# A change to a kernel

A Trainium2 kernel in raw Bass. Each change is traced through the code before it is run; then its result is given, and at the end why.

## The inputs

From the reference program:

~~~python
kernel_name = 'mk_flamingo_gated_d4_seqx_r8_63cf46'
~~~

The reference program's inputs, by name, type and shape:

~~~text
x: float32 [4, 256, 128]
ctx_1024: float32 [4, 1601, 128]
ctxb_2048x8: float32 [4, 1601, 8]
mask_1x1xSxS2_bk1: bool [1, 1, 256, 1601]
g_xattn: float32 [4]
g_ffn: float32 [4]
L0_xattn_Wq: float32 [128, 128]
L0_xattn_bq: float32 [128]
L0_xattn_Wk: float32 [128, 128]
L0_xattn_bk: float32 [128]
L0_xattn_Wv: float32 [128, 128]
L0_xattn_bv: float32 [128]
L0_xattn_Wo: float32 [128, 128]
L0_xattn_bo: float32 [128]
L0_ffn_W_fc: float32 [512, 128]
L0_ffn_ln_w: float32 [512]
L0_ffn_ln_b: float32 [512]
L0_ffn_W_proj: float32 [128, 512]
L1_xattn_q_w: float32 [128, 128]
L1_xattn_q_b: float32 [128]
L1_xattn_k_w: float32 [128, 128]
L1_xattn_k_b: float32 [128]
L1_xattn_v_w: float32 [128, 128]
L1_xattn_v_b: float32 [128]
L1_xattn_kg_w: float32 [128, 128]
L1_xattn_kg_b: float32 [128]
L1_xattn_vg_w: float32 [128, 128]
L1_xattn_vg_b: float32 [128]
L1_xattn_out_w: float32 [128, 128]
L1_xattn_out_b: float32 [128]
L1_xattn_gate: float32 []
L1_ffn_Wr: float32 [128, 8]
L1_ffn_W1: float32 [8, 128, 512]
L1_ffn_b1: float32 [8, 512]
L1_ffn_W2: float32 [8, 512, 128]
L1_ffn_b2: float32 [8, 128]
L2_xattn_wq: float32 [128, 128]
L2_xattn_wk: float32 [128, 128]
L2_xattn_wv: float32 [128, 128]
L2_xattn_wo: float32 [128, 128]
L2_ffn_w_freq_real: float32 [128, 128]
L2_ffn_w_freq_imag: float32 [128, 128]
L2_ffn_bias: float32 [128]
L3_xattn_Wq: float32 [128, 128]
L3_xattn_Wk: float32 [128, 128]
L3_xattn_Wv: float32 [128, 128]
L3_xattn_Wo: float32 [128, 128]
L3_ffn_gate_w: float32 [128, 8]
L3_ffn_gate_b: float32 [8]
L3_ffn_w1: float32 [8, 128, 256]
L3_ffn_b1: float32 [8, 256]
L3_ffn_w2: float32 [8, 256, 128]
L3_ffn_b2: float32 [8, 128]
~~~

## The kernel

This version passes the check below. Parts that the changes do not touch are left out, as marked.

~~~python
from contextlib import ExitStack
import concourse.bass as bass
from concourse import mybir
F32 = mybir.dt.float32
F16 = mybir.dt.float16
U8 = mybir.dt.uint8
ALU = mybir.AluOpType
ACT = mybir.ActivationFunctionType
AX = mybir.AxisListType
P = 128
B, S, D = 4, 256, 128
H, DH = 16, 8
S2 = 1601
TOK = B * S
LAYERS = 4
NT = TOK // P
QT = S // P
HG = 4
UNITS = B * H // HG
PAUSE = 2
PAIRS = HG // 2
R = 32
# ... lines 23 to 31 left out
FULL = S2 // P
TAIL = S2 - FULL * P
KT = FULL + 1
LKT = S // P
VW = D
E1, HID0, HID1, HID3 = 8, 512, 512, 256
def chunk_cols(nk):
    if nk == S2:
        w = S2 // 4
        return [(0, w + 1), (w, w + 1), (2 * w + 1, w), (3 * w + 1, w)]
    return [(0, nk)]
def ring(n, size):
    banks = [f % size for f in range(n)]
    if banks[-1] == banks[0]:
        banks[-1] = banks[-3]
    return banks
class Run:
    def __init__(self, index, layer, nk, mask, before):
# ... lines 50 to 56 stand in the diff
        self.kt = (nk + P - 1) // P
        self.fills = PAIRS * self.kt
        self.c = QT * PAIRS * len(self.chunks)
        self.uses = self.c + 1
        self.banks = ring(2 * self.fills, 3)
        self.u0 = before.u0 + UNITS if before else 0
        self.use0 = before.use0 + UNITS * before.uses if before else 0
        self.fill0 = before.fill0 + UNITS * before.fills if before else 0
        self.step0 = before.step0 + UNITS * before.kt if before else 0
    def step(self, j):
        n = len(self.chunks)
        if self.mask:
            qt, c, i = j // (2 * HG), j // HG % 2, (0, 2, 1, 3)[j % HG]
# ... lines 70 to 75 stand in the diff
        return next(d for d in range(1, 9) if self.banks[f - d] == self.banks[f])
    def use(self, n, k, first=False):
        return self.use0 + (k - (k > self.turn) if first else n * self.uses - 1 + k)
    def slot(self, par, k, first=False):
        return (k - (k > self.turn) if first else par + 1 + k) % 2
    def pieces(self, first=False):
        return [(k, None if k == self.turn else k - (k > self.turn)) for k in range(self.uses) if not (first and k == self.turn)]
def runs():
    out = []
    for layer, nk, mask in ((0, S2, False), (1, S, False), (1, S2, False), (2, S2, False), (3, S2, True)):
        out.append(Run(len(out), layer, nk, mask, out[-1] if out else None))
    return out
RUNS = runs()
LOCAL = 1
IN_DMAS = 16 * (1 + HG) // 2
FREE_SCORE, FREE_EXP, FREE_PT, FREE_PV = 2, 5, 2, 1
FREE_UP, FREE_HID, FREE_ACC, FREE_W = 4, 3, 8, 4
ROUTE_V = [(3, 12, 0), (15, 24, 12)]
SQUARE = [("L0_xattn_Wq", 0), ("L0_xattn_Wk", 0), ("L0_xattn_Wv", 0), ("L0_xattn_Wo", 0),
# ... lines 95 to 97 left out
          ("L3_xattn_Wq", 1), ("L3_xattn_Wk", 1), ("L3_xattn_Wv", 1), ("L3_xattn_Wo", 1)]
SQ = {n: i for i, (n, _) in enumerate(SQUARE)}
# ... lines 100 to 114 left out
NROW = _at
# ... lines 116 to 123 left out
def flamingo(nc, a, out):
    ctx = ExitStack()
    with ctx:
        def sb(name, shape, dt=F32):
            return ctx.enter_context(nc.sbuf_tensor(name, shape, dt))
        def sem(name):
            return ctx.enter_context(nc.semaphore(name))
# ... lines 131 to 135 left out
        wsq = sb("wsq", [P, len(SQUARE), D])
        ident = sb("ident", [P, P])
        ident16 = sb("ident16", [P, P], F16)
        mask_eye = sb("mask_eye", [P, P], F16)
        ones = sb("ones", [P, P])
        rows = sb("rows", [1, NROW])
# ... lines 142 to 144 left out
        ctxT = sb("ctxT", [P, 2, S2])
        k1c = sb("k1c", [P, 2, S2 + 1], F16)
        k2c = sb("k2c", [P, 2, S2 + 1], F16)
        v_all = sb("v_all", [P, B, KT, VW])
        v_loc = sb("v_loc", [P, B, LKT, VW])
        gate = sb("gate", [P, B, KT])
        gate_e = sb("gate_e", [P, B, KT])
        qf = sb("qf", [P, TOK])
        q1c = sb("q1c", [P, TOK], F16)
        q2c = sb("q2c", [P, TOK], F16)
        kp1 = [sb(f"kp1_{i}", [P, S2 + 1], F16) for i in range(2)]
        kp2 = [sb(f"kp2_{i}", [P, S2 + 1], F16) for i in range(2)]
        qp1 = [sb(f"qp1_{i}", [P, HG, S], F16) for i in range(2)]
        qp2 = [sb(f"qp2_{i}", [P, HG, S], F16) for i in range(2)]
        vg = [sb(f"vg_{i}", [P, KT, HG, R]) for i in range(2)]
        early_mem = [sb(f"early_{i}", [P, 2, HG, S]) for i in range(2)]
        pt = [m[:, 0, :, :] for m in early_mem]
        mx = [sb(f"mx_{i}", [P, QT * HG, 4]) for i in range(2)]
# ... lines 163 to 169 stand in the diff
        on_loc = sb("on_loc", [P, NT, D])
        rec = sb("rec", [P, NT, H])
        rec0 = sb("rec0", [P, NT, H])
# ... lines 173 to 207 left out
        early = early_mem[1][:, :, :, :].rearrange("p a b q -> p (a b q)")
        tern = early[:, 0:2 * HID0].rearrange("p (k d) -> p k d", k=2)
        tern_neg = early[:, 2 * HID0:4 * HID0].rearrange("p (k d) -> p k d", k=2)
# ... lines 211 to 216 stand in the diff
            "p (b k d) -> p b k d", b=2, d=D)
        mask8 = kp1[1][:, 0:S2].bitcast(U8).rearrange("p (t n) -> p t n", t=QT)
        wfc_raw = kp1[0][:, 0:2 * HID0].bitcast(F32).rearrange("p (c d) -> p c d", d=D)
        wpr_raw = kp2[0][:, 0:2 * HID0].bitcast(F32)
        gate_in = kp2[1][:, 0:2 * B * KT * 8].bitcast(F32).rearrange("p (b k c) -> p b k c", b=B, k=KT)
        above, tied = [k2c[:, i, 0:2 * NT * E1 * E1].bitcast(F32).rearrange("p (t e j) -> p t e j", t=NT, e=E1)
                       for i in range(2)]
        lk1, lk2 = [xn[:, 4 * i:4 * i + 4, :].rearrange("p t d -> p (t d)").bitcast(F16) for i in range(2)]
        free16 = v_all[:, :, :, :].rearrange("p b k d -> p (b k d)").bitcast(F16)
# ... lines 226 to 232 left out
        acc = on
        ytmp = on_loc
        pa = [ctx.enter_context(nc.psum_tensor(f"score_ring_{i}", [P, 2, 512], F32)) for i in range(2)]
        pe_ = [ctx.enter_context(nc.psum_tensor(f"exp_ring_{i}", [P, 512], F32)) for i in range(3)]
        po = ctx.enter_context(nc.psum_tensor("pv_bank", [P, 512], F32))
        PB = [pa[0][:, 0, :], pa[0][:, 1, :], pa[1][:, 0, :], pa[1][:, 1, :],
              pe_[0][:, :], pe_[1][:, :], pe_[2][:, :], po[:, :]]
        ctxT_d = dram("ctxT_d", [B, P, S2], F32)
        k_d = [dram(f"k_d{r.index}", [UNITS, P, r.nk], F16) for r in RUNS]
        q_d = [dram(f"q_d{l}", [UNITS, P, S], F16) for l in range(4)]
        ld_x, ld_w, ld_wt, ld_cols, ld_rows, ld_mask, ld_gate, ld_misc, ld_fc = [
            sem(n) for n in ("ld_x", "ld_w", "ld_wt", "ld_cols", "ld_rows", "ld_mask", "ld_gate", "ld_misc", "ld_fc")]
        consts = sem("consts")
        dconst = sem("dconst")
        padded0, padded = sem("padded0"), sem("padded")
        w_turned, w_kept = sem("w_turned"), sem("w_kept")
        prep_v = sem("prep_v")
        prep_a = sem("prep_a")
        prep_p = sem("prep_p")
        ctx_t, ctx_e = sem("ctx_t"), sem("ctx_e")
        prep_w, prep_p0, f_ve, f_rs, r_acc = [sem(n) for n in ("prep_w", "prep_p0", "f_ve", "f_rs", "r_acc")]
        ctx_in, ctx_out, c_ld, k_out, in1, in2, m_in, e_w = [
            [sem(f"{n}_{i}") for i in range(2)] for n in ("ctx_in", "ctx_out", "c_ld", "k_out", "in1", "in2", "m_in", "e_w")]
        ln_st, ln_mv, ln_ve, ln_rs, ln_xn, ln_t, ln_xt = [
            sem(n) for n in ("ln_st", "ln_mv", "ln_ve", "ln_rs", "ln_xn", "ln_t", "ln_xt")]
        q_ps, q_f, q_1, q_2, q_out, q_out2 = [sem(n) for n in ("q_ps", "q_f", "q_1", "q_2", "q_out", "q_out2")]
        k_ps, v_ps, k_1, k_2, v_ok = [sem(n) for n in ("k_ps", "v_ps", "k_1", "k_2", "v_ok")]
# ... lines 260 to 265 stand in the diff
            sem(n) for n in ("o_t", "o_rec", "o_inv", "o_n", "o_add", "on_t", "on_e", "y_ps", "y_t", "x_ok")]
        f_up, f_act, f_st0, f_st, f_n, f_t, f_ht, f_dn, f_x = [
            sem(n) for n in ("f_up", "f_act", "f_st0", "f_st", "f_n", "f_t", "f_ht", "f_dn", "f_x")]
# ... lines 269 to 275 stand in the diff
        row = lambda name, n: spread[:, ROW[name or "zero"]:ROW[name or "zero"] + n]
        def ln_at(layer, ffn):
            return 2 * layer + ffn
        @block.sync
        def _(sp):
            sp.dma_start(x[:, :, :], a["x"].rearrange("b (t p) d -> p (b t) d", p=P)).then_inc(ld_x, 16)
            def ctx_load(b):
                if b >= 2:
                    sp.wait_ge(ctx_t, 4 * (b - 1))
                sp.dma_start(ctx_raw[:, b % 2, 0:FULL, :],
                             a["ctx_1024"][b, 0:FULL * P, :].rearrange("(t p) d -> p t d", p=P)
                             ).then_inc(ctx_in[b % 2], 16)
                sp.dma_start(ctx_raw[0:TAIL, b % 2, FULL, :], a["ctx_1024"][b, FULL * P:S2, :]
                             ).then_inc(ctx_in[b % 2], 16)
            ctx_load(0)
            sp.wait_ge(dconst, 3)
# ... lines 292 to 298 left out
            for name, k in ROWS:
                if name != "zero":
                    src = a[name]
                    src = src.rearrange("(a n) -> a n", a=1) if len(src.shape) == 1 else src
                    sp.dma_start(rows[0:1, ROW[name]:ROW[name] + k], src).then_inc(ld_rows, 16)
            ctx_load(1)
            for b in range(B):
                sp.dma_start(gate_in[:, b, 0:FULL, :],
                             a["ctxb_2048x8"][b, 0:FULL * P, :].rearrange("(t p) c -> p t c", p=P)
                             ).then_inc(ld_gate, 16)
                sp.dma_start(gate_in[0:TAIL, b, FULL, :], a["ctxb_2048x8"][b, FULL * P:S2, :]).then_inc(ld_gate, 16)
# ... lines 310 to 317 left out
            def split_rows(dst, b, part):
                v = dst[4 * b:4 * b + 4].rearrange("g (i r) n -> (g i) r n", r=R)
                return v[:, DH * part:DH * part + DH, :]
            def constant_rows(r):
                for b in range(B):
                    sp.dma_start(k_d[r.index][4 * b:4 * b + 4].rearrange("g (i r) n -> (g i) r n", r=R)[:, KQ:R, :],
                                 one16[:, 0:r.nk]).then_inc(padded0, 16)
            def k_prep(r):
                g = r.ctx
                if r.layer == 0:
                    sp.wait_ge(dconst, 4)
                    constant_rows(r)
                    ctx_load(2)
                else:
                    for i in range(2):
                        sp.wait_ge(ctx_out[i], 16 * B // 2)
# ... lines 334 to 339 stand in the diff
                        sp.dma_start(ctxT_d[b], ctxT[:, b % 2, :]).then_inc(ctx_out[b % 2], 16)
                        if b == 0:
                            ctx_load(3)
                    elif b + 2 < B:
                        c_load(r, g, b + 2)
                    k_store(r, g, b)
                    if b == 1:
                        sp.wait_ge(q_out, 16 * (12 + 8 * r.layer))
                        if r.layer:
                            sp.wait_ge(q_out2, 16 * 4 * r.layer)
                        if r.layer == 0:
# ... lines 351 to 357 stand in the diff
                        else:
                            sp.wait_ge(k_out[0], 48 * (B // 2 * g + 1))
                        loads_start(RUNS[LOCAL] if r.layer == 1 else r)
# ... lines 361 to 365 left out
            def k_store(r, g, b):
                n = B * g + b
                sp.wait_ge(k_1, 4 * (n + 1))
                for part in (0, 2):
                    sp.dma_start(split_rows(k_d[r.index], b, part), k1c[:, b % 2, 0:S2]).then_inc(k_out[b % 2], 16)
                sp.wait_ge(k_2, 4 * (n + 1))
                sp.dma_start(split_rows(k_d[r.index], b, 1), k2c[:, b % 2, 0:S2]).then_inc(k_out[b % 2], 16)
            def q_store(l):
                sp.wait_ge(q_2, 2 * (l + 1))
                for b in range(B):
                    for part, src in ((0, q1c), (1, q1c), (2, q2c))[:2 if l else 3]:
                        sp.dma_start(split_rows(q_d[l], b, part), src[:, b * S:b * S + S]).then_inc(q_out, 16)
            def pass1(r, n, par):
                sp.dma_start(kp1[par][:, 0:r.nk], k_d[r.index][n]).then_inc(in1[par], 16)
                for i in range(HG):
                    sp.dma_start(qp1[par][R * i:R * i + KQ, i, :], q_d[r.layer][n, R * i:R * i + KQ, :]
                                 ).then_inc(in1[par], 16)
            def pass2(r, n, par):
                sp.dma_start(kp2[par][:, 0:r.nk], k_d[r.index][n]).then_inc(in2[par], 16)
                for i in range(HG):
                    sp.dma_start(qp2[par][R * i:R * i + KQ, i, :], q_d[r.layer][n, R * i:R * i + KQ, :]
                                 ).then_inc(in2[par], 16)
            def loads_start(r):
                pass1(r, 0, 0)
                pass1(r, 1, 1)
                if r.u0:
                    sp.wait_ge(fill, r.fill0)
                pass2(r, 0, 0)
            def loads(r):
                def maxima(n, par):
                    for h in range(PAIRS):
                        lo = 2 * R * h + KQ
                        sp.dma_start(qp2[par][lo:lo + 1, 2 * h:2 * h + 2, :], ms[par][2 * h:2 * h + 2, :]
                                     ).then_inc(m_in[par], 16)
                def unit(n, par, p1=True, p2=True, first=False):
                    sp.wait_ge(m_ok, r.u0 + n + 1)
                    sp.sem_inc(passed_sp, 1)
                    if p1:
                        pass1(r, n + 2, par)
                    sp.wait_ge(score_free, FREE_SCORE + (r.use(n + 1, r.turn) if p2 else
                                                         r.use0 + UNITS * r.uses - 1) + 1)
                    maxima(n, par)
                    if p2:
                        if not first:
                            sp.wait_ge(fill, r.fill0 + n * r.fills)
# ... lines 411 to 443 left out
            sp.dma_start(out.rearrange("b (t p) d -> p (b t) d", p=P), x[:, :, :]).then_inc(stored, 16)
            sp.wait_ge(stored, 16)
        @block.gpsimd
        def _(pool):
            pool.memset(ident[:, :], 0.0).then_inc(consts, 1)
            pool.memset(ident16[:, :], 0.0).then_inc(consts, 1)
            pool.memset(mask_eye[:, :], 0.0).then_inc(consts, 1)
# ... lines 451 to 466 left out
            def norm(s):
                for m in range(2):
                    half = slice(4 * m, 4 * m + 4)
                    pool.wait_ge(ln_mv, NT * s + 4 * m + 4)
                    pool.tensor_scalar(var_eps[:, half], mv[:, half, 1], LN_EPS, None, ALU.add).then_inc(ln_ve, 1)
                    pool.wait_ge(ln_ve, 2 * s + m + 1)
                    pool.tensor_tensor(rstd[:, half], var_eps[:, half], minus_half[:, half], ALU.pow).then_inc(ln_rs, 1)
            def local_store():
                pool.wait_ge(lk_2, 2)
                for b in range(B):
                    rows_ = k_d[LOCAL][4 * b:4 * b + 4].rearrange("g (i r) n -> (g i) r n", r=R)
# ... lines 478 to 480 left out
            def expert_bias(which, hid, bcol):
                cc = hid // P
                biases = cols[:, COL[bcol]:COL[bcol] + E1 * cc].rearrange("p (e c) -> p e c", c=cc)
                with pool.Fori(0, E1 // 2) as t:
                    for k in range(2):
# ... lines 486 to 488 left out
                        pool.sem_inc(passed_p, 1)
# ... lines 490 to 518 left out
            for l in range(LAYERS):
                norm(ln_at(l, 0))
                if l:
                    pool.wait_ge(q_2, 2 * (l + 1))
                    for b in range(B):
                        pool.dma_start(
                            q_d[l][4 * b:4 * b + 4].rearrange("g (i r) n -> (g i) r n", r=R)[:, 2 * DH:3 * DH, :],
                            q2c[:, b * S:b * S + S]).then_inc(q_out2, 16)
                if l == 1:
                    local_store()
                if l == 0:
                    weights([w for w in enumerate(SQUARE) if w[1][1]])
                    pool.wait_ge(dconst, 4)
# ... lines 532 to 536 left out
                    pool.wait_ge(prep_v, 3)
# ... lines 538 to 540 left out
                if l == 1:
                    pool.wait_ge(o_n, NT * 3)
                    pool.tensor_tensor(on[:, :, :], on[:, :, :], on_loc[:, :, :], ALU.add).then_inc(o_add, 1)
# ... lines 544 to 546 left out
                if l == 0:
                    for m in range(2):
                        half = slice(4 * m, 4 * m + 4)
                        pool.wait_ge(f_st, 4 * (m + 1))
                        pool.tensor_scalar(var_eps[:, half], mv[:, half, 1], LN_EPS, None, ALU.add
                                           ).then_inc(f_ve, 1)
                        pool.wait_ge(f_ve, m + 1)
                        pool.tensor_tensor(rstd[:, half], var_eps[:, half], minus_half[:, half], ALU.pow
                                           ).then_inc(f_rs, 1)
        @block.scalar
        def _(act):
            act.sem_inc(exped, FREE_EXP)
            act.sem_inc(o_ok, FREE_PV)
            act.sem_inc(e_act, FREE_UP)
            act.dma_start(mask8[:, :, :], a["mask_1x1xSxS2_bk1"].rearrange("a b (t p) n -> p (a b t) n", p=P)
                          ).then_inc(ld_mask, 16)
            act.dma_start(wfc_raw[:, :, :], a["L0_ffn_W_fc"].rearrange("(c p) d -> p c d", p=P)).then_inc(ld_fc, 16)
            act.dma_start(wpr_raw[:, :], a["L0_ffn_W_proj"]).then_inc(ld_fc, 16)
            def spread_vectors():
                act.wait_ge(prep_p, 1)
                act.activation(cols[:, :], PB[0][:, 0:NCOL], ACT.Copy).then_inc(prep_a, 1)
                act.wait_ge(prep_p, 2)
                act.activation(spread[:, 0:512], PB[1], ACT.Copy).then_inc(prep_a, 1)
                act.wait_ge(prep_p, 3)
                act.activation(spread[:, 512:NROW], PB[2][:, 0:NROW - 512], ACT.Copy).then_inc(prep_a, 1)
# ... lines 572 to 574 left out
            def weights():
                for m in range(0, len(TURNED), 4):
                    k = min(4, len(TURNED) - m)
# ... lines 578 to 583 stand in the diff
                act.activation(wfcT[:, :], PB[7], ACT.Copy).then_inc(prep_a, 1)
                act.wait_ge(prep_p, 5)
                act.activation(wprT[:, :, :], PB[4].rearrange("p (c d) -> p c d", c=4), ACT.Copy).then_inc(prep_a, 1)
                act.wait_ge(prep_p, 6)
                act.activation(a12[:, :, :], PB[5][:, 0:2 * D].rearrange("p (k d) -> p k d", k=2), ACT.Copy
                               ).then_inc(prep_a, 1)
                act.wait_ge(prep_p, 7)
                act.activation(mfreq[:, :], PB[6][:, 0:D], ACT.Copy, scale=1.0 / D).then_inc(prep_a, 1)
            def ctx_turned(b):
                if b >= 2:
                    act.wait_ge(ctx_out[b % 2], 16 * (b // 2))
                for m in range(4):
                    k = min(4 * P, S2 - m * 4 * P)
                    act.wait_ge(ctx_t, 4 * b + m + 1)
                    act.activation(ctxT[:, b % 2, m * 4 * P:m * 4 * P + k], PB[4 + m][:, 0:k], ACT.Copy
                                   ).then_inc(ctx_e, 1)
            def normT(s):
                for m in range(2):
                    act.wait_ge(ln_t, 2 * s + m + 1)
                    act.activation(xnT[:, m * 512:m * 512 + 512], PB[m], ACT.Copy).then_inc(ln_xt, 1)
            def k_split(r):
                g = r.ctx
                w = S2 // 4
                for b in range(B):
# ... lines 608 to 620 left out
                    for c in range(0 if BV[r.index] else 4):
                        k = 4 if c < 3 else 1
                        pr = P if c < 3 else TAIL
# ... lines 624 to 639 left out
            def attention(r):
                def evac(n):
                    act.wait_ge(pv, FREE_PT + r.step0 + (n + 1) * r.kt)
                    act.activation(o_all[:, n, :], po[:, 0:S], ACT.Copy).then_inc(o_ok, 1)
                def unit(n, par, prev=True):
                    for s in range(r.kt):
                        g = (par * r.kt + s) % 2
                        rows_ = r.keys(s)
                        act.wait_ge(pv, FREE_PT - 1 + r.step0 + n * r.kt + s)
                        for h in range(PAIRS):
                            act.wait_ge(fill, r.fill0 + n * r.fills + PAIRS * s + h + 1)
                            bank = pe_[r.banks[par * r.fills + PAIRS * s + h]]
                            act.activation(pt[g][0:rows_, 2 * h:2 * h + 2, :],
                                           bank[0:rows_, :].rearrange("p (i q) -> p i q", q=S),
                                           ACT.Exp).then_inc(exped, 1)
# ... lines 655 to 662 left out
            def post(l):
                for m in range(2):
                    act.wait_ge(on_t, 2 * l + m + 1)
                    act.activation(onT[:, m * 512:m * 512 + 512], PB[4 + m], ACT.Copy).then_inc(on_e, 1)
# ... lines 667 to 675 left out
            def route(which):
                for m in range(2):
                    sl = slice(m * 512, m * 512 + 512)
                    act.wait_ge(ln_xt, 2 * ln_at(2 * which + 1, 1) + m + 1)
                    act.activation(xs[0][:, sl], xnT[:, sl], ACT.Copy).then_inc(x_1, 1)
                act.wait_ge(r_v, ROUTE_V[which][0])
                act.activation(lex[:, :, :], lsh[:, :, :], ACT.Exp).then_inc(r_a, 1)
                for m in range(2):
                    act.wait_ge(r_ct, 2 * which + m + 1)
                    act.activation(combT[:, m * 512:m * 512 + 512], PB[2 + m][0:E1, :], ACT.Copy).then_inc(r_cc, 1)
# ... lines 686 to 701 left out
            for l in range(LAYERS):
# ... lines 703 to 706 left out
                for r in RUNS:
                    if r.layer == l and not r.local:
# ... lines 709 to 723 left out
        def _(dve):
            dve.memset(cols_raw[:, :], 0.0).then_inc(dconst, 1)
            dve.memset(rows[0:1, :], 0.0).then_inc(dconst, 1)
            dve.memset(gate_in[:, :, :, :], 0.0).then_inc(dconst, 1)
            dve.memset(one16[:, :], 1.0).then_inc(dconst, 1)
# ... lines 729 to 736 stand in the diff
                dve.tensor_reduce(wabs[:, 1:2], wpr_raw[:, :], AX.X, ALU.add, apply_absolute_value=True).then_inc(prep_w, 1)
                dve.wait_ge(prep_p0, 1)
                half = 0.5 / (HID0 * D)
                dve.tensor_scalar(whalf[:, 0, :], PB[7][:, 0:2], half, 0.5e-6, ALU.mult, ALU.add).then_inc(prep_w, 1)
# ... lines 741 to 750 left out
                dve.tensor_reduce(gate[:, :, :], gate_in[:, :, :, :], AX.X, ALU.add, apply_absolute_value=True
                                  ).then_inc(prep_v, 1)
                dve.wait_ge(prep_a, 6)
                dve.tensor_scalar(gate_e[:, :, :], gate_e[:, :, :], 1.0, None, ALU.add).then_inc(prep_v, 1)
                dve.wait_ge(prep_v, 2)
                dve.reciprocal(gate[:, :, :], gate_e[:, :, :]).then_inc(prep_v, 1)
                dve.tensor_scalar(lgate[:, 1:2], lgate[:, 0:1], 1.0, None, ALU.add).then_inc(prep_v, 1)
                dve.wait_ge(prep_v, 4)
# ... lines 759 to 770 stand in the diff
            dve.wait_ge(ld_x, 16)
            def statistics(s, m):
                if s:
                    dve.wait_ge(x_ok, NT * (s - 1) + 4 * m + 4)
# ... lines 775 to 785 left out
            def k_split(r):
                g = r.ctx
                w = S2 // 4
                for b in range(B):
# ... lines 790 to 801 left out
                    for c in range(4 if BV[r.index] else 0):
                        k = 4 if c < 3 else 1
                        pr = P if c < 3 else TAIL
# ... lines 805 to 833 left out
            def attention(r):
                cpt = 2 if r.mask else len(r.chunks)
                def piece(n, par, k, j, first):
# ... lines 837 to 840 left out
                    if r.mask:
                        dve.wait_ge(score_free, r.use(n, k, first) + (k != r.turn + 1))
                        dve.sem_inc(passed, 1)
                        dve.tensor_tensor_reduce(
# ... lines 845 to 847 left out
                            accum_out=mx[par][:, qt * HG + i, c // 2:c // 2 + 1]).then_inc(score_free, 1)
# ... lines 849 to 879 left out
            def heads_out(r):
                dst = on_loc if r.local else on
                bank = lambda T: PB[T % 4].rearrange("p (h c) -> p h c", c=R)
                for m in range(0, NT, 4):
                    for T in range(m, m + 4):
                        dve.wait_ge(o_t, NT * r.index + T + 1)
                        dve.tensor_scalar(rec0[:, T, :], bank(T)[:, :, DH], TINY, None, ALU.max).then_inc(o_rec, 1)
# ... lines 887 to 896 left out
            def residual(s, bank_of, bias, gate_col, ready, at, then):
                for m in range(2):
                    dve.wait_ge(ready, at + m + 1)
                    y = PB[bank_of + m].rearrange("p (k d) -> p k d", k=4)
                    if bias:
                        dve.tensor_tensor(ytmp[:, 4 * m:4 * m + 4, :], y,
                                          row(bias, D).unsqueeze(1).broadcast_to([P, 4, D]), ALU.add).then_inc(y_t, 1)
# ... lines 904 to 1064 left out
        def _(pe):
            pe.wait_ge(consts, 12)
            pe.sem_inc(pv, FREE_PT)
            pe.sem_inc(e_dn, FREE_HID)
            def ctx_turn(b):
                pe.wait_ge(ctx_in[b % 2], 32 * (b // 2 + 1))
                for m in range(4):
# ... lines 1072 to 1075 left out
                    for k in range(4 * m, min(4 * m + 4, KT)):
                        pr = P if k < FULL else TAIL
                        ins = pe.transpose(PB[4 + m][:, (k % 4) * P:(k % 4) * P + pr], ctx_raw[0:pr, b % 2, k, :],
                                           ident[0:pr, 0:pr])
                    ins.then_inc(ctx_t, 1)
            def spread_vectors():
# ... lines 1082 to 1084 left out
                pe.matmul(PB[1], ones[0:1, :], rows[0:1, 0:512], start=True, stop=True).then_inc(prep_p, 1)
                pe.matmul(PB[2][:, 0:NROW - 512], ones[0:1, :], rows[0:1, 512:NROW], start=True, stop=True
# ... lines 1087 to 1089 left out
            def weights():
                pe.wait_ge(k_2, 8)
                pe.wait_ge(v_ok, 8)
                pe.wait_ge(ld_wt, 16 * len(TURNED))
                for m in range(len(TURNED)):
# ... lines 1095 to 1100 stand in the diff
                for c in range(4):
                    ins = pe.transpose(PB[7][:, c * P:c * P + P], tern[:, 0, c * D:c * D + D], ident[:, :])
                ins.then_inc(prep_p, 1)
# ... lines 1104 to 1109 left out
                pe.matmul(PB[5][:, 0:D], wfreq[:, 1, :], S_, start=False, stop=True)
                pe.matmul(PB[5][:, D:2 * D], wfreq[:, 1, :], C_, start=True, stop=False)
                pe.matmul(PB[5][:, D:2 * D], wfreq[:, 0, :], N_, start=False, stop=True).then_inc(prep_p, 1)
# ... lines 1113 to 1119 stand in the diff
                    ins = pe.transpose(PB[T // 4][:, (T % 4) * P:(T % 4) * P + P], xn[:, T, :], ident[:, :])
                    if T % 4 == 3:
                        ins.then_inc(ln_t, 1)
            def kv(r):
                g = r.ctx
                w = S2 // 4
                pe.wait_ge(q_f, 2 * (r.layer + 1))
                for b in range(B):
# ... lines 1128 to 1142 left out
                    for c in range(4):
                        if b:
                            pe.wait_ge(v_ok, 4 * (n - 1) + c + 1)
                        for k in range(4 * c, min(4 * c + 4, KT)):
                            pr = P if k < FULL else TAIL
                            ins = pe.matmul(PB[4 + c][0:pr, (k % 4) * VW:(k % 4) * VW + VW],
                                            ctxT[:, b % 2, k * P:k * P + pr], sq(WV[r.index]), start=True, stop=True)
# ... lines 1150 to 1169 left out
            def attention(r):
                def turn(par, slot, use):
                    pe.wait_ge(score_free, use + FREE_SCORE - 1)
                    for qt in range(QT):
                        ins = pe.transpose(pa[slot][:, 0, :].bitcast(F16)[0:HG, qt * P:qt * P + P],
                                           m16[par][:, qt, :], ident16[:, :])
                    ins.then_inc(score, 1)
                def piece(n, par, k, first=False, half=0):
                    use, slot = r.use(n, k, first), r.slot(par, k, first)
                    if k == r.turn:
                        pe.wait_ge(m_ok, r.u0 + n)
                        turn(1 - par, slot, use)
# ... lines 1182 to 1196 stand in the diff
                    pe.wait_ge(exped, FREE_EXP + r.fill0 + n * r.fills + PAIRS * s + h - r.back(f) + 1)
                    if s == 0 and h == 0:
# ... lines 1199 to 1214 stand in the diff
                        pe.wait_ge(o_ok, r.u0 + n + 1)
                    pe.wait_ge(exped, FREE_EXP + r.fill0 + n * r.fills + PAIRS * (s + 1))
                    g, rows_ = (par * r.kt + s) % 2, r.keys(s)
                    for j in range(HG):
                        ins = pe.matmul(po[R * j:R * j + R, 0:S], vg[par][0:rows_, s, j, :], pt[g][0:rows_, j, :],
                                        start=(s == 0), stop=(s == r.kt - 1))
                    ins.then_inc(pv, 1)
                def unit(n, par, prev=True, ahead="unit"):
                    todo = [(1, k) for k in range(r.ahead, r.uses)] if ahead else []
                    if ahead == "unit":
                        todo += [None] * r.pause + [(2, k) for k in range(r.ahead)]
                    elif ahead:
                        todo += [None]
                    total, given = len(todo), 0
                    if ahead == "rest":
# ... lines 1230 to 1236 stand in the diff
                                    piece(n + d, (par + d) % 2, k, half=1 - h)
                                elif ahead == "rest" and PAIRS * s + h >= r.fills - r.gap:
                                    pe.wait_ge(m_ok, r.u0 + UNITS)
                                    turn(1, 1, r.use0 + UNITS * r.uses - 1)
                                elif ahead == "rest":
                                    break
                                given += 1
                        if s:
                            product(n, par, s - 1)
                        elif prev:
# ... lines 1247 to 1252 stand in the diff
                    piece(1, 1, k)
                unit(0, 0, prev=False)
                with pe.Fori(0, UNITS // 2 - 2) as t:
# ... lines 1256 to 1258 left out
                unit(UNITS - 2, 0, ahead="rest")
                unit(UNITS - 1, 1, ahead=None)
                product(UNITS - 1, 1, r.kt - 1)
            def heads_out(r, tiles):
                if tiles[0] == 0:
                    pe.wait_ge(score_free, FREE_SCORE + r.use0 + UNITS * r.uses)
                pe.wait_ge(o_ok, FREE_PV + r.u0 + (tiles[-1] // QT + 1) * HG)
                for T in tiles:
                    b, qt = T // QT, T % QT
                    if T >= 4:
                        pe.wait_ge(o_n, NT * r.index + T - 3)
                    for g in range(HG):
                        ins = pe.transpose(PB[T % 4][:, g * P:g * P + P], o_all[:, HG * b + g, qt * P:qt * P + P],
                                           ident[:, :])
                    ins.then_inc(o_t, 1)
            def project(l):
                if l == 1:
                    pe.wait_ge(o_add, 1)
                for T in range(NT):
                    ins = pe.transpose(PB[4 + T // 4][:, (T % 4) * P:(T % 4) * P + P], on[:, T, :], ident[:, :])
# ... lines 1279 to 1422 left out
~~~

## The check

Each version is built for the chip and then run in the instruction-level simulator with its race detector on. The run must end, and the outputs must be finite and agree with the reference within bounds. A version can fail by a data race, a semaphore race, a deadlock, NaN or inf, wrong values, a read of memory that it has not written, or a refusal by the build. The simulator fills memory that was never written with NaN and refuses most reads of bytes that still belong to an earlier tile. The race detector takes semaphore waits and drains, with what follows from them, as order. Queue order serves between TensorE's matmuls and transposes, except in the row-tile case below; on another engine it does not order a compute instruction's write after an earlier compute instruction's read, whatever the distance. It also counts as data races, when nothing orders them, two engines on one PSUM bank and 32-partition quadrant, reads included; two matmuls from different row tiles of one tiling mode into one bank and quadrant; and two Pool instructions in which different Q7 cores both read or both write the same 16 partitions, the cores being counted from each operand's start partition. A wait on an engine's compute instruction covers its earlier compute instructions. Most reads of SBUF or PSUM bytes last written under another tensor's name are refused, padding included.

## Change 1, to the kernel above

~~~diff
--- before.py
+++ after.py
@@ -50,7 +50,7 @@
         self.index, self.layer, self.nk, self.mask = index, layer, nk, mask
         self.ctx = {0: 0, 2: 1, 3: 2, 4: 3}.get(index)
         self.local = nk == S
-        self.turn, self.ahead = (2, 5) if self.local else (3, 7)
+        self.turn, self.ahead = (0, 5) if self.local else (3, 7)
         self.pause = 0 if self.local else PAUSE
         self.tail, self.gap = (3, 2) if self.local else (16, 6)
         self.chunks = chunk_cols(nk)
@@ -70,6 +70,8 @@
             return qt, [(i, 2 * c), (i, 2 * c + 1)]
         qt, c, m = j // (PAIRS * n), j // PAIRS % n, j % PAIRS
         return qt, [(m, c), (PAIRS + m, c)]
+    def rows(self, h):
+        return slice(0, P) if self.local else slice(2 * R * h, 2 * R * h + 2 * R)
     def keys(self, s):
         return min(P, self.nk - s * P)
     def back(self, f):
@@ -163,7 +165,7 @@
         nm = [sb(f"nm_{i}", [P, QT, HG]) for i in range(2)]
         m16 = [sb(f"m16_{i}", [P, QT, HG], F16) for i in range(2)]
         ms = [sb(f"ms_{i}", [HG, S], F16) for i in range(2)]
-        mask01 = sb("mask01", [P, QT, S2], F16)
+        maskT = sb("maskT", [P, KT, S], F16)
         mask_add = sb("mask_add", [P, QT, 4, S2 // 4 + 1], F16)
         o_all = sb("o_all", [P, UNITS, S])
         on = sb("on", [P, NT, D])
@@ -211,6 +213,9 @@
         h0 = o_all[:, :, :].rearrange("p u q -> p (u q)").rearrange("p (t n) -> p t n", n=HID0)
         hT = [m[:, :, :, :].rearrange("p a b q -> p (a b q)").rearrange("p (c n) -> p c n", c=4) for m in early_mem]
         one16 = v_loc[:, :, :, :].rearrange("p b k d -> p (b k d)").bitcast(F16)[:, 0:S2]
+        mask01 = [m[:, :, :].rearrange("p t d -> p (t d)").bitcast(F16)[:, 0:S2] for m in (on, on_loc)]
+        maskX = wsq[:, 0:SQ["L3_xattn_Wq"], :].rearrange("p k d -> p (k d)").bitcast(F16)[:, 0:KT * S].rearrange(
+            "p (k q) -> p k q", q=S)
         masked = [m.bitcast(F16)[:, 0:2 * (S2 // 4 + 1)].rearrange("p (z n) -> p z n", z=2)
                   for m in (wfcT[:, :], wprT[:, :, :].rearrange("p c d -> p (c d)"))]
         ctx_raw = o_all[:, :, :].rearrange("p u q -> p (u q)")[:, 0:2 * KT * D].rearrange(
@@ -260,6 +265,7 @@
         lk_ps, lk_1, lk_2, lk_out, lv_ok = [sem(n) for n in ("lk_ps", "lk_1", "lk_2", "lk_out", "lv_ok")]
         score, score_free = sem("score"), sem("score_free")
         mx_done, m_ok = sem("mx_done"), sem("m_ok")
+        mask_t, mask_e, prep_m, mask_x = [sem(n) for n in ("mask_t", "mask_e", "prep_m", "mask_x")]
         fill, exped = sem("fill"), sem("exped")
         pv, o_ok, vg_ok = sem("pv"), sem("o_ok"), sem("vg_ok")
         o_t, o_rec, o_inv, o_n, o_add, on_t, on_e, y_ps, y_t, x_ok = [
@@ -269,7 +275,8 @@
         r_ps, r_v, r_a, r_ct, r_cc, r_b = [sem(n) for n in ("r_ps", "r_v", "r_a", "r_ct", "r_cc", "r_b")]
         e_up, e_act, e_dn, e_acc, e_b = [sem(n) for n in ("e_up", "e_act", "e_dn", "e_acc", "e_b")]
         x_1, x_2, e_w1, e_w2, e_h2 = [sem(n) for n in ("x_1", "x_2", "e_w1", "e_w2", "e_h2")]
-        stored, passed, passed_sp, passed_p = [sem(n) for n in ("stored", "passed", "passed_sp", "passed_p")]
+        stored, passed, passed_sp, passed_p, passed_pe = [
+            sem(n) for n in ("stored", "passed", "passed_sp", "passed_p", "passed_pe")]
         block = ctx.enter_context(nc.Block())
         sq = lambda name: wsq[:, SQ[name], :]
         col = lambda name, k=0: cols[:, (COL[name] if name else ZCOL) + k:(COL[name] if name else ZCOL) + k + 1]
@@ -334,6 +341,10 @@
                     c_load(r, g, 0)
                     c_load(r, g, 1)
                 q_store(r.layer)
+                if r.mask:
+                    for i in range(2):
+                        sp.dma_start(maskX[2 * R * i:2 * R * i + 2 * R, :, :],
+                                     maskT[2 * R * (1 - i):2 * R * (1 - i) + 2 * R, :, :]).then_inc(mask_x, 16)
                 for b in range(B):
                     if r.layer == 0:
                         sp.wait_ge(ctx_e, 4 * b + 4)
@@ -351,7 +362,8 @@
                             sp.wait_ge(padded0, 16 * B)
                             sp.wait_ge(dconst, 9)
                             sp.wait_ge(prep_w, 10)
-                            sp.wait_ge(prep_v, 11)
+                            sp.wait_ge(prep_v, 10)
+                            sp.wait_ge(prep_m, QT)
                         if r.layer == 1:
                             sp.wait_ge(padded, 16 * B * (len(RUNS) - 1))
                             sp.wait_ge(lk_out, 16 * 12)
@@ -578,6 +590,13 @@
                     act.wait_ge(w_turned, m // 4 + 1)
                     act.activation(wsq[:, TURNED[m]:TURNED[m] + k, :], PB[m // 4][:, 0:k * D].rearrange(
                         "p (k d) -> p k d", k=k), ACT.Copy).then_inc(w_kept, 1)
+                for m in range((KT + 1) // 2):
+                    k = min(2, KT - 2 * m)
+                    pr = P if k == 2 else TAIL
+                    act.wait_ge(mask_t, m + 1)
+                    act.activation(maskT[0:pr, 2 * m:2 * m + k, :],
+                                   PB[m % 4].bitcast(F16)[0:pr, 0:k * S].rearrange("p (k q) -> p k q", q=S), ACT.Copy
+                                   ).then_inc(mask_e, 1)
                 act.wait_ge(prep_v, 1)
                 act.activation(gate_e[:, :, :], gate[:, :, :], ACT.Exp, scale=-10.0 / 8, bias=1.0).then_inc(prep_a, 1)
                 act.wait_ge(prep_p, 4)
@@ -729,8 +748,12 @@
             dve.memset(v_all[:, :, FULL, :], 0.0).then_inc(dconst, 1)
             for m in qp1 + qp2:
                 dve.memset(m[:, :, :], 0.0).then_inc(dconst, 1)
+            dve.memset(maskT[:, FULL, :], 0.0).then_inc(dconst, 1)
             def weights():
-                dve.wait_ge(dconst, 5)
+                dve.wait_ge(dconst, 10)
+                dve.wait_ge(ld_mask, 16)
+                for qt in range(QT):
+                    dve.tensor_copy(mask01[qt], mask8[:, qt, :]).then_inc(prep_m, 1)
                 dve.wait_ge(ld_fc, 32)
                 dve.tensor_reduce(wabs[:, 0:1], wfc_raw[:, :, :].rearrange("p c d -> p (c d)"), AX.X, ALU.add,
                                   apply_absolute_value=True).then_inc(prep_w, 1)
@@ -759,12 +782,10 @@
                 dve.reciprocal(lgate[:, 0:1], lgate[:, 1:2]).then_inc(prep_v, 1)
                 dve.wait_ge(prep_v, 5)
                 dve.tensor_scalar(lgate[:, 2:3], lgate[:, 0:1], -1.0, 1.0, ALU.mult, ALU.add).then_inc(prep_v, 1)
-                dve.wait_ge(ld_mask, 16)
-                dve.tensor_copy(mask01[:, :, :], mask8[:, :, :]).then_inc(prep_v, 1)
                 for c, (lo, w) in enumerate(chunk_cols(S2)):
                     dve.tensor_scalar(mask_add[:, :, c, 0:w], mask8[:, :, lo:lo + w], -BIG, None, ALU.mult
                                       ).then_inc(prep_v, 1)
-                dve.wait_ge(prep_v, 11)
+                dve.wait_ge(prep_v, 10)
             dve.sem_inc(score_free, FREE_SCORE)
             dve.sem_inc(e_acc, FREE_ACC)
             dve.sem_inc(e_w2, FREE_W)
@@ -1095,6 +1116,18 @@
                     ins = pe.transpose(PB[m // 4][:, (m % 4) * D:(m % 4) * D + D], wraw[:, m, :], ident[:, :])
                     if m % 4 == 3 or m == len(TURNED) - 1:
                         ins.then_inc(w_turned, 1)
+                pe.wait_ge(prep_m, QT)
+                for m in range((KT + 1) // 2):
+                    pe.wait_ge(w_kept, min(4, m + 1))
+                    if m >= 4:
+                        pe.wait_ge(mask_e, m - 3)
+                    for z in range(min(2, KT - 2 * m)):
+                        s = 2 * m + z
+                        pr = min(P, S2 - s * P)
+                        for qt in range(QT):
+                            ins = pe.transpose(PB[m % 4].bitcast(F16)[0:pr, z * S + qt * P:z * S + qt * P + P],
+                                               mask01[qt][:, s * P:s * P + pr], ident16[:, :])
+                    ins.then_inc(mask_t, 1)
                 pe.wait_ge(prep_w, 2)
                 pe.matmul(PB[7][:, 0:2], ones[:, :], wabs[:, :], start=True, stop=True).then_inc(prep_p0, 1)
                 pe.wait_ge(prep_w, 10)
@@ -1113,7 +1146,7 @@
                 pe.wait_ge(prep_a, 9)
                 pe.matmul(PB[6][:, 0:D], a12[:, 0, :], C_, start=True, stop=False)
                 pe.matmul(PB[6][:, 0:D], a12[:, 1, :], N_, start=False, stop=True).then_inc(prep_p, 1)
-                pe.wait_ge(w_kept, 4)
+                pe.wait_ge(mask_e, (KT + 1) // 2)
             def normT(s):
                 for T in range(NT):
                     pe.wait_ge(ln_xn, NT * s + T + 1)
@@ -1182,15 +1215,20 @@
                         return
                     j = k - (k > r.turn)
                     pe.wait_ge(score_free, use + FREE_SCORE - 1)
-                    if k == 0:
+                    if j == 0:
                         pe.wait_ge(in1[par], IN_DMAS * (r.u0 + n - par + 2))
                     qt, banks = r.step(j)
                     w = r.chunks[banks[0][1]][1]
                     for z in (half, 1 - half):
                         i, c = banks[z]
-                        at, rows_ = r.chunks[c][0], slice(2 * R * (i // 2), 2 * R * (i // 2) + 2 * R)
-                        ins = pe.matmul(pa[slot][:, z, 0:w], qp1[par][rows_, i, qt * P:qt * P + P],
-                                        kp1[par][rows_, at:at + w], start=True, stop=True)
+                        at, rows_ = r.chunks[c][0], r.rows(i // 2)
+                        if r.mask:
+                            pe.sem_inc(passed_pe, 1)
+                        for t in range(2 if r.mask else 1):
+                            q = slice(2 * R * t, 2 * R * t + 2 * R) if r.mask else slice(0, P)
+                            ins = pe.matmul(pa[slot][q, z, 0:w],
+                                            qp1[par][rows_, i, qt * P + q.start:qt * P + q.stop],
+                                            kp1[par][rows_, at:at + w], start=True, stop=True)
                     ins.then_inc(score, 1)
                 def fills(n, par, s, h):
                     f = par * r.fills + PAIRS * s + h
@@ -1199,16 +1237,30 @@
                         pe.wait_ge(in2[par], IN_DMAS * (r.u0 + n - par + 2))
                         pe.wait_ge(m_in[par], 16 * (r.u0 + n - par + 2))
                     bank, rows_ = pe_[r.banks[f]], r.keys(s)
-                    half = slice(2 * R * h, 2 * R * h + 2 * R)
-                    ins = pe.matmul(bank[0:rows_, :], kp2[par][half, s * P:s * P + rows_],
-                                    qp2[par][half, 2 * h:2 * h + 2, :], start=True, stop=True, skip_group_check=r.mask)
-                    if r.mask:
-                        for qt in range(QT):
-                            ins = pe.matmul(bank[0:rows_, :].rearrange("p (i q) -> p i q", q=S)[:, :, qt * P:qt * P + P],
-                                            mask01[:, qt, s * P:s * P + rows_],
-                                            mask_eye[:, :].unsqueeze(1).broadcast_to([P, 2, P]),
-                                            start=False, stop=True, skip_group_check=True)
-                    ins.then_inc(fill, 1)
+                    pe.matmul(bank[0:rows_, :], kp2[par][r.rows(h), s * P:s * P + rows_],
+                              qp2[par][r.rows(h), 2 * h:2 * h + 2, :], start=True, stop=True).then_inc(fill, 1)
+                def masked_fills(n, par, s):
+                    f = par * r.fills + PAIRS * s
+                    if s == 0:
+                        pe.wait_ge(in2[par], IN_DMAS * (r.u0 + n - par + 2))
+                        pe.wait_ge(m_in[par], 16 * (r.u0 + n - par + 2))
+                    for h in range(PAIRS):
+                        pe.wait_ge(exped, FREE_EXP + r.fill0 + n * r.fills + PAIRS * s + h - r.back(f + h) + 1)
+                    pe.sem_inc(passed_pe, 1)
+                    tiles = [(h, t, min(2 * R, r.keys(s) - 2 * R * t)) for h in range(PAIRS) for t in range(2)]
+                    for h, t, m in tiles:
+                        at = s * P + 2 * R * t
+                        pe.matmul(pe_[r.banks[f + h]][2 * R * t:2 * R * t + m, :], kp2[par][r.rows(h), at:at + m],
+                                  qp2[par][r.rows(h), 2 * h:2 * h + 2, :], start=True, stop=True, skip_group_check=True)
+                    for h, t, m in tiles:
+                        at = 2 * R * h
+                        ins = pe.matmul(
+                            pe_[r.banks[f + h]][2 * R * t:2 * R * t + m, :].rearrange("p (i q) -> p i q", q=S),
+                            mask_eye[r.rows(h), at:at + m],
+                            (maskT if h == t else maskX)[r.rows(h), s, :].unsqueeze(1).broadcast_to([2 * R, 2, S]),
+                            start=False, stop=True, skip_group_check=True)
+                        if t == 1:
+                            ins.then_inc(fill, 1)
                 def product(n, par, s):
                     if s == 0:
                         pe.wait_ge(vg_ok, r.u0 + n + 1)
@@ -1230,7 +1282,10 @@
                         total = len(todo) * r.fills // r.tail
                     for s in range(r.kt):
                         for h in range(PAIRS):
-                            fills(n, par, s, h)
+                            if not r.mask:
+                                fills(n, par, s, h)
+                            elif h == 0:
+                                masked_fills(n, par, s)
                             while given < min(len(todo), (PAIRS * s + h + 1) * total // r.fills):
                                 if todo[given]:
                                     d, k = todo[given]
@@ -1247,6 +1302,8 @@
                             product(n - 1, 1 - par, r.kt - 1)
                         if ahead is None and s == r.kt // 2:
                             heads_out(r, range(0, NT // 2))
+                if r.mask:
+                    pe.wait_ge(mask_x, 32)
                 for k, _ in r.pieces(first=True):
                     piece(0, 0, k, first=True)
                 for k in range(r.ahead):
~~~

### Trace

1. Hunks, in order.
 - `turn` of the local run goes from 2 to 0.
 - New `rows(h)`: all 128 rows for the local run, else 64.
 - `mask01` stops being its own tensor; `maskT` [128,13,256] F16 is new.
 - `mask01` becomes two F16 views, on `on` and `on_loc`; `maskX` is a view on `wsq`.
 - New semaphores: `mask_t, mask_e, prep_m, mask_x, passed_pe`.
 - SP copies swapped halves of `maskT` into `maskX`; its layer-0 wait becomes `prep_v` 10 plus `prep_m` 2.
 - ACT evacuates the mask transposes from banks 0-3.
 - DVE zeroes `maskT[:, FULL, :]`, and moves and splits the mask copy.
 - PE transposes the mask; its end-of-weights wait becomes `mask_e` 7.
 - `piece` waits `in1` at j == 0 and splits masked scores into two 64-column tiles.
 - `fills` is simplified; `masked_fills` is new, is called at h == 0, and attention waits `mask_x` 32.

2. Local turn = 0: do uses and slots still alternate? uses = 2·2·1+1 = 5. First pieces k = 1..4 give use 0..3 and slots 0,1,0,1. Unit 1, k = 0 gives use 1·5-1+0 = 4, slot (1+1+0)%2 = 0. k = 1 gives use 5, slot 1; k = 4 gives use 8, slot 0. Unit 2, k = 0 (par 0) gives use 9, slot 1. The final `turn(1, 1, r.use0 + UNITS * r.uses - 1)` is use 79, slot 1. Consistent.

3. With turn first, does a wait close a circle? `piece(1,1,0)` waits `m_ok` at u0+1, which needs unit 0's four pieces; all four are issued by the `first=True` loop. `if j == 0:` places the `in1` wait at k = 1, the first score matmul; `if k == 0` would never have reached it, since the turn returns earlier. SP's wait for `r.use(n + 1, r.turn)` + 1 follows the same method. The DVE code that makes m16 and `m_ok` (lines 849-879) is left out, so its half rests on those helpers. Nothing printed opposes it.

4. Local K = 128: are the other pair's rows clean? `for m in qp1 + qp2: dve.memset(m[:, :, :], 0.0)` zeroes everything. DMAs fill only rows 32i..32i+KQ of head i, and `maxima` fills row 64h+KQ for heads 2h, 2h+1 only. kp rows are whole: K parts plus ones through `constant_rows`, awaited by `padded` and `lk_out`. The added products are zero, and every local matmul uses one row tile.

5. Mask copy on DVE: `dconst` counts 4 + 1 + 4 + 1 = 10, matching `wait_ge(dconst, 10)`; SP's 9 still covers qp. `on` holds 8·128·4 = 4096 bytes, 2048 F16, above 1601. The copies read `mask8` after `ld_mask`. Later visible uses of `on` and `on_loc` (heads_out, ytmp) follow PE's `o_t` or later results, hence follow the transposes. Other aliases of these two tensors than the printed `acc` and `ytmp`, if any, stand in left-out lines.

6. `prep_v` recounted: gate 1, gate_e 2, gate reciprocal 3, lgate 4, 5, 6, mask_add 7-10. Total 10, matching both edited waits; the printed Pool wait is 3. SP may overwrite `kp1[1]` (mask8) only after both readers: `prep_v` 10 and `prep_m` 2.

7. PE mask transposes: 7 rounds. m = 0 waits `w_kept` 1, uses bank 0, columns 0..511 in F16 (half the bank). m = 3 waits `w_kept` 4, bank 3. m = 4 waits `mask_e` 1, bank 0. m = 6 waits `mask_e` 3, bank 2, one s with pr = 65. `w_kept` does reach 4, since the old code waited on it. Output dtype equals input dtype and pairs are aligned, as the Trainium skill's PSUM page wants for 2-byte transposes.

8. ACT evacuation: m < 6 writes 128 rows by two steps; m = 6 writes 65 rows of step 12. Is the WAW with DVE's memset ordered? dconst 10, then `prep_m`, `mask_t`, ACT: yes. Rows 65-127 of step 12 are zeros, so no NaN. Circle check: PE awaits `prep_m`, produced at the start of DVE `weights` after loads only; ACT's mask loop needs only `mask_t`; PE then meets `prep_w` as before, and DVE's `prep_p0` follows. No cycle. `mask_e` 7 also frees banks 0-3 for the work that follows.

9. `maskX` space: 13·256 = 3328 F16, which is 13 square matrices. SQUARE shows four L0 entries and four L3 entries with three lines hidden between; ten entries there give index 14, or 3584 F16. Are those weights dead? The DMA follows `q_store(3)`, whose `q_2` 8 comes after layer 3's q projection, hence after PE's layer 0-2 matmuls. L3's K, V, O weights sit at or above the cut. `maskT` reaches SP ordered through `mask_e`, PE, `q_2`. The two DMAs write disjoint halves, all rows; PE awaits the full 32.

10. Masked score: for head i both z banks use row tile i//2, and t = 0, 1 write partitions 0-63 and 64-127. Could a different row tile meet the same bank? j = 2 (head 1) and j = 3 (head 3) share a slot across the turn, but `score_free` lies between, through DVE. `score` is on the last matmul, and TensorE completes in order by the Trainium skill's tensor engine page.

11. `masked_fills` banks: f and f+1 in a ring of 3. n = 52 and 51%3 = 0 equals banks[0], so banks[51] = banks[49] = 1. The pair (50,51) uses 2 and 1: distinct. Score matmul and mask matmul of bank f+h both use `rows(h)`, so one row tile per bank. Reuse by the other h is behind `exped`.

12. Accumulation: does `start=True` at t = 1 wipe t = 0? The Trainium skill's PSUM page says clearing goes by bank and written quadrants; 64t starts a separate quadrant pair. At s = 12, t = 1, m = 1: quadrant 2 only, bits set, then the mask adds. `fill` comes on (0,1) and (1,1), two per step, as ACT expects.

13. Mask algebra: h = 0, t = 1: stationary `mask_eye[0:64, 0:64]`, moving `maskX[0:64]` = maskT[64:128], output partitions 64-127. h = 1, t = 0: `mask_eye[64:128, 64:128]`, `maskX[64:128]` = maskT[0:64]. h == t reads maskT directly. Key and query axes are right, N = 2·256 = 512, both operands F16 on the same partitions.

14. Does waiting for both banks first deadlock? f+1 needs exp of f-2, i.e. step s-1. That exp needs `pv` for products through s-3; PE has issued through s-2. At s = 0, f = 1 has back 2: the last exp of unit n-1 needs product 10, and product 11 is issued. f = 51 has back 2 and needs step 11's exp: fine. Pieces are given after either h as before.

15. `passed_pe` has no waiter, so no semaphore race. Space: maskT 6656 against 6404 bytes, 252 more per partition.

16. Forecast: no fault found. The riskiest new access is the DMA into `wsq` as `maskX`, closed by `sp.wait_ge(q_2, 2 * (l + 1))` and PE's `mask_x` 32. What remains open is hidden DVE turn handling and hidden aliases of `on`/`on_loc`. A pass is expected.

Verdict before the run: it passes the check (chance of passing: 77 in 100).

### Result

The version passed the check. It also gave the right result on a Trainium2 chip.

## Why change 1 passed

A near version failed with a data race:

~~~text
RaceCondition: Single-core race (core 0)
READ(kp1_0) without proper synchronization with prior op WRITE(kp1_0) that updates in1_0 to 656, but this READ only waited on in1_0 >= 640. The prior op is SDMA packets on HWDGE queue of SP (qSPDynamicHW) engines 0,1,2,3,4,5,6,7,8,9,10,11,12,13,14,15 (#287 on engine 0).
Prior Instruction I-375 :  SP DMACopy wait:S[lk_out]>=192 out=[dt.float16@kp1_0_set:[[1602, 128], [1, 256]]] in=[dt.float16@k_d1_set:[[256, 128], [1, 256]]] queue=qSPDynamicHW mode=Copy oob_is_err=True cce_op=AluOpType.bypass single_packet=False ant_dge_precooked=True  update:S[in1_0]+=16
[cut]
~~~

From that version to this one:

~~~diff
--- before.py
+++ after.py
@@ -1216,5 +1216,5 @@
                     j = k - (k > r.turn)
                     pe.wait_ge(score_free, use + FREE_SCORE - 1)
-                    if k == 0:
+                    if j == 0:
                         pe.wait_ge(in1[par], IN_DMAS * (r.u0 + n - par + 2))
                     qt, banks = r.step(j)
~~~

The easiest place to break is the local run's first score matmul. With `self.turn` at 0, `piece` takes k = 0 as the turn and returns before the `in1` wait. The first scores are then k = 1, where `j = k - (k > r.turn)` is 0, so `if j == 0:` puts the wait there. For turn 3, j == 0 is k == 0, so the other runs do not change.

The near version kept `if k == 0:`, and its run shows the loss. IN_DMAS is 16·5//2 = 40. Run 0's last wait on `in1_0` is unit 14: 40·(0+14+2) = 640, the message's "only waited on in1_0 >= 640". I-375 loads `kp1_0` from `k_d1`, the first of the local run's five `pass1` transfers, and makes 656. The right wait is 40·(16+0+2) = 720 = 640 + 5·16, the full set. The printed part of the message does not name the reader; it is likely the first local score matmul reading `kp1[par]`.

The rule is in the check's text and the message: only semaphore waits and drains, with what follows from them, order that read after the load. The Trainium skill's DMA page agrees for the chip: data has landed only at the full completion count. The passing version also ran right on the chip; the near one on a chip: not run.

The trace in hindsight. The forecast was right. Step 3 decided it: it put the wait at k = 1 and said `if k == 0` "would never have reached it"; it did not work out the 720.

Step 4 is false in "ones through `constant_rows`, awaited by `padded` and `lk_out`": the printed `constant_rows` increments `padded0`, and its printed call is for the layer-0 run. The local run's constant rows, counted by `padded`, are in left-out lines.

Step 3 (the DVE turn handling), step 5 (aliases of `on` and `on_loc`), step 9 (SQUARE index 14) and step 15 (no waiter on `passed_pe`) leaned on left-out lines. The passes settle the outcome for these in this check and on that chip run, not the hidden lines themselves.

To carry over. When a reorder makes index 0 of a piece loop return early, check that any wait tied to that index moves to the first piece that really reads the loaded buffer, and that its value covers all of that load's DMAs.
